# A change to a kernel

A Trainium2 kernel in raw Bass for eight cores. Each change is traced through the code before it is run; then its result is given, and at the end why.

## The inputs

From the reference program:

~~~python
kernel_name = 'mk_prb_d1_jaxref_4096_1995b4'
~~~

The reference program's inputs, by name, type and shape, before any split over the cores:

~~~text
L0_attn_x: float32 [1, 8192, 4096]
L0_attn_Wq: float32 [4096, 4096]
L0_attn_bq: float32 [4096]
L0_attn_Wk: float32 [4096, 4096]
L0_attn_bk: float32 [4096]
L0_attn_Wv: float32 [4096, 4096]
L0_attn_bv: float32 [4096]
L0_attn_bias_weight: float32 [16, 3]
L0_ffn_weight: float32 [4096, 4096]
~~~

## The kernel

This version passes the check below. Parts that the changes do not touch are left out, as marked.

~~~python
import contextlib
import math
import numpy as np
import ml_dtypes
import concourse.bass as bass
import concourse.mybir as mybir
F32 = mybir.dt.float32
BF16 = mybir.dt.bfloat16
A = mybir.AluOpType
AX = mybir.AxisListType.X
ACT = mybir.ActivationFunctionType
BF = ml_dtypes.bfloat16
L = 8192
DM = 4096
FS = 512
HD = 256
NM = 16
KCH = 32
NG = 8
NS = 16
MCN = 64
EPS = 1e-5
MAGIC = 12582912.0
KB = 1024
LA = 2
WSLOT = 12
TM = 3
def _build_tables():
# ... lines 29 to 32 left out
    C = np.zeros((n, n, n), dtype=np.float32)
# ... lines 34 to 49 left out
def host_constants():
    C, rev, met = _build_tables()
    biv = C[:, :, [4, 5, 6]]
    scale = 1.0 / math.sqrt(HD)
    bivf = np.ascontiguousarray(biv.transpose(2, 0, 1).reshape(3, 64)).astype(np.float32)
    rconst = np.tile(np.repeat(rev, 8)[None, :], (2, 1)).astype(np.float32)
    dconst = np.tile((scale * np.diag(rev * met)).reshape(1, 64), (2, 1)).astype(np.float32)
    return dict(bivf=bivf, rconst=rconst, dconst=dconst)
def build():
    nc = bass.Bass("TRN2", target_bir_lowering=False)
    d_x = nc.dram_tensor("x", [L, DM], F32, kind="ExternalInput").ap()
    d_xf = nc.dram_tensor("xf", [32, 4, 128, 2048], F32, kind="ExternalInput").ap()
    d_id = nc.dram_tensor("ident", [128, 128], BF16, kind="ExternalInput").ap()
    d_xsl = nc.dram_tensor("xsl", [L, FS], F32, kind="ExternalInput").ap()
    d_wq = nc.dram_tensor("wq", [NG, 128, 4, 512], F32, kind="ExternalInput").ap()
    d_wk = nc.dram_tensor("wk", [NG, 128, 4, FS], F32, kind="ExternalInput").ap()
    d_wv = nc.dram_tensor("wv", [NG, 128, 4, FS], F32, kind="ExternalInput").ap()
    d_wf = nc.dram_tensor("wf", [DM, DM], F32, kind="ExternalInput").ap()
    d_wfs = nc.dram_tensor("wfs", [NG, 128, 4, FS], F32, kind="ExternalInput").ap()
    d_bq = nc.dram_tensor("bq", [128, 4], F32, kind="ExternalInput").ap()
    d_bk = nc.dram_tensor("bk", [128, 4], F32, kind="ExternalInput").ap()
    d_bv = nc.dram_tensor("bv", [1, FS], F32, kind="ExternalInput").ap()
    d_bwT = nc.dram_tensor("bwT", [3, 2], F32, kind="ExternalInput").ap()
    d_bivf = nc.dram_tensor("bivf", [3, 64], F32, kind="ExternalInput").ap()
    d_rc = nc.dram_tensor("rconst", [2, 64], F32, kind="ExternalInput").ap()
    d_dc = nc.dram_tensor("dconst", [2, 64], F32, kind="ExternalInput").ap()
    d_out = nc.dram_tensor("out", [L, FS], F32, kind="ExternalOutput").ap()
    d_kscr = nc.dram_tensor("k_scr", [FS, L], BF16, kind="Internal").ap()
    d_qscr = nc.dram_tensor("q_scr", [FS, L], BF16, kind="Internal").ap()
    d_vscr = nc.dram_tensor("v_scr", [L, FS], BF16, kind="Internal").ap()
    d_rows = nc.dram_tensor("rows_scr", [3, L], F32, kind="Internal").ap()
    d_y0 = nc.dram_tensor("y0_scr", [L, HD], F32, kind="Internal").ap()
    ARENA_PP = 207 * KB + 512
    arena = nc.sbuf_tensor("arena", [128, ARENA_PP], mybir.dt.uint8).__enter__()
    base = nc.lookup_mloc(arena).addr
    def at(name, shape, dtype, off):
        end = off + int(np.prod(shape[1:])) * mybir.dt.size(dtype)
        assert end <= ARENA_PP, (name, end)
        return nc.alloc_sbuf_tensor_at(name, shape, dtype, offset=base + off)
    RA, RB, RC, RD, RE, RF = (0, 32 * KB, 64 * KB + 256, 96 * KB + 256, 128 * KB + 256, 160 * KB + 256)
    RG = RF + 32 * KB
    wkT = at("wkT", [128, KCH, FS], BF16, RA)
    wqT = at("wqT", [128, KCH, FS], BF16, RB)
    wvT = at("wvT", [128, KCH, FS], BF16, RC)
    K_res = at("Kres", [128, 2, L], BF16, RA)
# ... lines 95 to 103 left out
    firstb = [at(f"firstb{i}", [128, 2048], BF16, RC + 8 * KB * i) for i in range(4)]
    stg = at("stg", [128, 2048], BF16, RG)
    bc = at("bc", [128, 2, 512], F32, RG)
    c_id = at("c_id", [128, 128], BF16, RB + 32 * KB)
# ... lines 108 to 115 left out
    def sb(n, s, d):
        off = _pk[0]
        t = at(n, s, d, off)
        _pk[0] = off + ((int(np.prod(s[1:])) * mybir.dt.size(d) + 31) // 32) * 32
        return t
# ... lines 121 to 132 left out
    _pk[0] = RG + 12 * KB
    stat = sb("stat", [128, NM, 4, 4], F32)
    sx_all = sb("sx_all", [128, 64], F32)
    rmul = sb("rmul", [128, 64], F32)
    ones_b = sb("ones_b", [128, 128], BF16)
    c_T = sb("c_T", [128, 256], BF16)
    bkT = sb("bkT", [128, 4], F32)
    bqT = sb("bqT", [128, 4], F32)
    bqTb = sb("bqTb", [128, 4], BF16)
    bqe = sb("bqe", [128, 4], F32)
    c_eps = sb("c_eps", [128, 1], F32)
    nmx = sb("nmx", [128, 4, NM], F32)
    nqk = sb("nqk", [128, 2], F32)
    nsr = sb("nsr", [128, 2], F32)
    eb = sb("eb", [128, 1], F32)
    st_bn = sb("st_bn", [128, 48], F32)
    st_mv = sb("st_mv", [128, 8, 2], F32)
    st_sd = sb("st_sd", [128, 8], F32)
    mx2 = sb("mx2", [128, 2, 4], F32)
    mn2 = sb("mn2", [128, 2, 4], F32)
    prow = sb("prow", [128, 32], F32)
    c_bivf = at("c_bivf", [3, 64], F32, RA + 30 * KB)
    c_rc = at("c_rc", [2, 64], F32, RA + 30 * KB + 256)
    c_dc = at("c_dc", [2, 64], F32, RA + 30 * KB + 512)
    c_bwT = at("c_bwT", [3, 2], F32, RA + 30 * KB + 768)
    c_A = at("c_A", [2, 64], F32, RA + 31 * KB)
    c_Abf = at("c_Abf", [2, 64], BF16, RA + 31 * KB + 256)
    es = contextlib.ExitStack()
    pb = [es.enter_context(nc.psum_tensor(f"pb{i}", [128, 512], F32)) for i in range(8)]
    s_bank = (6, 4, 5)
    f_bank = (6, 7, 2, 3)
    t_bank = ((4, 5, 6), (0, 1), (6,))
    def sem(name):
        return es.enter_context(nc.semaphore(name))
    s_cst, s_abf, s_amm, s_tdma, s_ini = sem("CST"), sem("ABF"), sem("AMM"), sem("TDMA"), sem("INI")
    s_bqm, s_bqe = sem("BQM"), sem("BQE")
    s_ld = [sem(f"LD{i}") for i in range(4)]
    s_vself, s_aself, s_pself = sem("VSELF"), sem("ASELF"), sem("PSELF")
    s_wkc, s_wvc, s_wqc = sem("WKCAST"), sem("WVCAST"), sem("WQCAST")
    s_tf = [sem(f"TMFIRST{i}") for i in range(4)]
    s_wkl = [sem(f"WKLOAD{i}") for i in range(8)]
    s_wql = [sem(f"WQLOAD{i}") for i in range(8)]
    s_wvl = [sem(f"WVLOAD{i}") for i in range(8)]
    s_mv, s_sd = sem("MEANVAR"), sem("STDDEV")
    s_xnt = [sem(f"XNTOK{h}") for h in range(2)]
    s_tg, s_te = sem("TRGROUP"), sem("TREV")
    s_bs, s_rg = sem("BNHALF"), sem("RANGED")
    s_mean, s_rs = sem("MEANS"), sem("RSTDS")
    s_rowm, s_rowr, s_rowf = sem("MEANROW"), sem("RSTDROW"), sem("RMULROW")
    s_bcm, s_bcr, s_bc2 = sem("MEANBC"), sem("RSTDBC"), sem("FFNBC")
    s_xc, s_sc, s_rm = sem("CENTRED"), sem("SCALED"), sem("RMUL")
    s_fold = sem("FOLD")
    s_fev = [sem(f"FOLDEV{i}") for i in range(2)]
    s_pg, s_ev = sem("PROJGROUP"), sem("PROJEV")
    s_ob = [sem(f"OBSTORE{i}") for i in range(4)]
    s_sq, s_nm, s_nr = sem("SQUARE"), sem("NORMMM"), sem("NORMRED")
    s_pr, s_fr = sem("PROJROWS"), sem("FFNROWS")
    s_nq, s_nsq, s_eb = sem("NORMMAX"), sem("NORMSQRT"), sem("EXPBIAS")
    s_kc = [sem(f"KCHUNK{i}") for i in range(8)]
    s_vc = [sem(f"VCHUNK{i}") for i in range(8)]
    s_one = sem("VONES")
    s_q2 = [sem(f"Q2LD{i}") for i in range(2)]
# ... lines 195 to 212 left out
    def units_of(m):
        if m < 4:
            return range(16 + 5 * (m - 2), 21 + 5 * (m - 2))
        return range(26 + 4 * (m - 4), min(30 + 4 * (m - 4), 4 * NM))
    plan = {}
    for m in range(2, NM):
        tm = [("tm", u // 4, 2 * (u % 4) + h) for u in units_of(m) for h in range(2)] if m < NM - 2 else []
        fm = [("fm", m + 1, g) for g in range(8)] if m + 1 < NM else []
        if m == 2:
            order = tm[:8] + fm + tm[8:]
        elif m == 3:
            order = tm[:2] + [t for p in zip(fm, tm[2:6]) for t in p] + fm[4:] + tm[6:]
        else:
            order = [t for p in zip(fm, tm[:4]) for t in p] + fm[len(tm[:4]):] + tm[4:]
        plan[m] = order
        tiles += order
    pos = {t: n for n, t in enumerate(tiles)}
    def ring_free(t):
        if t[0] == "tm":
            u = 4 * t[1] + t[2] // 2
            if t[1] >= TM:
                return (s_rg, ranged(u)) if early_range(t[1], t[2] // 2) else (s_bs, 2 * u + t[2] % 2 + 1)
            return (s_xnt[1], u + 1) if t[2] % 2 else (s_tg, 8 * u + 8)
        if t[0] == "fm":
            return s_xc, 8 * (t[1] - TM) + t[2] + 1
        if t[0] == "wq":
            return s_wqc, t[2] + 1
        return s_wvc, t[2] + 1
    def landed(t):
        if t[0] == "tm" and t[1] == 0 and t[2] >= 4:
            return s_tf[t[2] - 4], 16
        if t[0] in ("wq", "wv"):
            return (s_wql if t[0] == "wq" else s_wvl)[t[2]], 16
        n = pos[t]
        return s_ld[n % 4], 16 * (n // 4 + 1 - (3 if t[1] else 0))
    def tm_tile(m, g):
        if m == 0 and g >= 4:
            return first[g - 4], firstb[g - 4]
        n = pos["tm", m, g]
        return ring[n % 4], ringb[n % 4]
    def wq_tile(g):
        return first[g - 4] if g >= 4 else ring[pos["wq", 0, g] % 4]
    def early_range(m, lc):
        return m >= 6 and lc >= 2
    def ranged(u):
        return sum(early_range(v // 4, v % 4) for v in range(u + 1))
# ... lines 259 to 268 left out
            per += [("wi", 0, g) for g in range(8)]
        if s > WSLOT:
            per += [("xi", 0, g) for g in range(8) if g // 4 == s - WSLOT - 1]
        tiles2.append(per)
    assert nwf == 64 and not late
    last_late = {m: max(g for per in tiles2 for k, m_, g in per if k == "tm" and m_ == m) for m in range(NM)}
    flat2 = [t for per in tiles2 for t in per]
    pos2 = {t: n for n, t in enumerate(flat2)}
    others = [t for t in flat2 if t[0] != "xi"]
    def ring2_free(t):
        if t[0] == "xi":
            return s_xit, 8 * t[1] + t[2] + 1
        return s_t2, others.index(t) + 1
    flat3 = [("xi", lt, g) for lt in range(1, NS) for g in range(8)]
    pos3 = {t: n for n, t in enumerate(flat3)}
    def norm_bank(m, j):
        return 7 if m == 1 else 6 + j % 2
    def tr_bank(m, t):
        if m == 1 and t >= 48:
            return 4 + t % 2
        return t_bank[m][t % len(t_bank[m])]
    def pv_done(i):
        s, mc = divmod(i, MCN)
        return (s_ac, 4 * (s + 1)) if mc >= MCN - 2 else (s_pv, 62 * s + mc + 1)
    def tile_src(t):
        kind, m, g = t
        if kind == "fm":
            return d_xf[2 * m + g % 2, g // 2]
        if kind == "xi":
            return d_xf[2 * m + g // 4, g % 4]
        if kind == "tm":
            r = (4 * m + g // 2) * 128
            return d_x[r:r + 128, (g % 2) * 2048:(g % 2 + 1) * 2048]
        if kind == "wf":
            return d_wf[(g // 2) * 128:(g // 2 + 1) * 128, (g % 2) * 2048:(g % 2 + 1) * 2048]
        return {"wk": d_wk, "wv": d_wv, "wq": d_wq, "wi": d_wfs}[kind][g].rearrange("p a b -> p (a b)")
    def chunks(t, width):
        return t[:].rearrange("p (a b) -> p a b", b=width)
    def load(e, t):
        n = pos[t]
        if n >= 4:
            e.wait_ge(*ring_free(tiles[n - 4]))
        e.dma_start(out=ring[n % 4][:], in_=tile_src(t)).then_inc(landed(t)[0], 16)
    def sync_prog(e):
# ... lines 313 to 324 left out
        def k_chunk(h, c):
            e.dma_start(out=K_res[:, :, c * 1024:(c + 1) * 1024],
                        in_=d_kscr[h * HD:(h + 1) * HD, c * 1024:(c + 1) * 1024].rearrange(
                            "(a p) t -> p a t", p=128)).then_inc(s_kc[c], 16)
        def v_chunk(h, c):
            e.dma_start(out=V_res[:, 8 * c:8 * c + 8, 0:HD],
                        in_=d_vscr[c * 1024:(c + 1) * 1024, h * HD:(h + 1) * HD].rearrange(
                            "(a p) f -> p a f", p=128)).then_inc(s_vc[c], 16)
        def q_load(s):
            h, lt = divmod(s, NS)
            e.dma_start(out=q2[s % 2][:], in_=d_qscr[h * HD:(h + 1) * HD, lt * 512:(lt + 1) * 512].rearrange(
                "(a p) t -> p a t", p=128)).then_inc(s_q2[s % 2], 16)
# ... lines 337 to 377 left out
        def y_load(lt, lc):
            r = lt * 512 + lc * 128
            if lt:
                e.wait_ge(s_out[lc], 16 * lt)
            e.wait_ge(s_yst[lc], 16 * (lt + 1))
            e.dma_start(out=yt[lc][:, 0:HD], in_=d_y0[r:r + 128, :]).then_inc(s_yl[lc], 16)
            e.dma_start(out=yt[lc][:, HD:FS], in_=d_xsl[r:r + 128, HD:FS]).then_inc(s_yl[lc], 16)
        def load3(t):
            n = pos3[t]
            if n >= 2:
                e.wait_ge(*ring2_free(flat3[n - 2]))
            e.dma_start(out=ring[n % 2][:], in_=tile_src(t)).then_inc(s_l3[n % 2], 16)
# ... lines 390 to 401 left out
        for lc in range(4):
            e.wait_ge(s_out[lc], 16 * NS)
    def vector_prog(e):
        nv = [0]
        def then_self(inst):
            nv[0] += 1
            inst.then_inc(s_vself, 1)
        def wait_self():
            e.wait_ge(s_vself, nv[0])
        e.memset(stat[:].rearrange("p a b c -> p (a b c)"), 0.0)
        e.memset(c_eps[:], EPS)
        e.memset(ones_b[:], 1.0)
        e.memset(c_T[:], 0.0).then_inc(s_ini, 1)
        def bilinear():
            e.wait_ge(s_cst, 16 * 7)
            e.wait_ge(s_amm, 1)
            then_self(e.tensor_mul(out=c_A[:], in0=pb[7][0:2, 0:64], in1=c_rc[:]))
            wait_self()
            then_self(e.tensor_add(out=c_A[:], in0=c_A[:], in1=c_dc[:]))
            then_self(e.tensor_copy(out=bqTb[:], in_=bqT[:]))
            wait_self()
            e.tensor_copy(out=c_Abf[:], in_=c_A[:]).then_inc(s_abf, 1)
        def range_half(src, g, last):
            then_self(e.reduce_max(out=mx2[:, g % 2, g // 2:g // 2 + 1], in_=src, axis=AX))
            e.tensor_reduce(out=mn2[:, g % 2, g // 2:g // 2 + 1], in_=src, axis=AX, op=A.min).then_inc(last, 1)
        def moments(m, lc):
            u = 4 * m + lc
            if u:
                e.wait_ge(s_mv, u)
            for h in range(2):
                e.wait_ge(*landed(("tm", m, 2 * lc + h)))
                src = tm_tile(m, 2 * lc + h)[0]
                for i in range(4):
                    j = h * 4 + i
                    inst = e.bn_stats(out=st_bn[:, j * 6:j * 6 + 6], in_=src[:, i * 512:(i + 1) * 512])
                    if i < 3:
                        then_self(inst)
                    else:
                        inst.then_inc(s_bs, 1)
            wait_self()
            e.wait_ge(s_bs, 2 * u + 2)
            if u >= 8:
                e.wait_ge(s_sd, u - 7)
            e.bn_aggr(out=st_mv[:, u % 8, :], in_=st_bn[:]).then_inc(s_mv, 1)
        def means(m, lc):
            u = 4 * m + lc
            e.wait_ge(s_mv, u + 1)
            e.tensor_copy(out=stat[:, m, 1, lc:lc + 1], in_=st_mv[:, u % 8, 0:1]).then_inc(s_mean, 1)
        def rstds(m, lc):
            u = 4 * m + lc
            e.wait_ge(s_sd, u + 1)
            e.reciprocal(out=stat[:, m, 0, lc:lc + 1], in_=st_sd[:, u % 8:u % 8 + 1]).then_inc(s_rs, 1)
        def spread(m, lc):
            if not early_range(m, lc):
                return
            for h in range(2):
                src = tm_tile(m, 2 * lc + h)[0][:]
                then_self(e.reduce_max(out=mx2[:, h, lc:lc + 1], in_=src, axis=AX))
                inst = e.tensor_reduce(out=mn2[:, h, lc:lc + 1], in_=src, axis=AX, op=A.min)
                if h == 0:
                    then_self(inst)
                else:
                    inst.then_inc(s_rg, 1)
            wait_self()
            e.wait_ge(s_rg, ranged(4 * m + lc))
            then_self(e.tensor_max(out=stat[:, m, 2, lc:lc + 1], in0=mx2[:, 0, lc:lc + 1], in1=mx2[:, 1, lc:lc + 1]))
            then_self(e.tensor_tensor(out=stat[:, m, 3, lc:lc + 1], in0=mn2[:, 0, lc:lc + 1],
                                      in1=mn2[:, 1, lc:lc + 1], op=A.min))
        def normed_tokens(m, lc):
            u = 4 * m + lc
            means(m, lc)
            rstds(m, lc)
            e.wait_ge(s_mean, u + 1)
            e.wait_ge(s_rs, u + 1)
            halves = tm_tile(m, 2 * lc), tm_tile(m, 2 * lc + 1)
            for h in range(2):
                if u:
                    e.wait_ge(s_tg, 8 * u - 4 + 4 * h)
                if h:
                    e.wait_ge(s_xnt[0], u + 1)
                e.tensor_scalar(out=halves[0][1][:] if h else stg[:], in0=halves[h][0][:],
                                scalar1=stat[:, m, 1, lc:lc + 1], scalar2=stat[:, m, 0, lc:lc + 1],
                                op0=A.subtract, op1=A.mult).then_inc(s_xnt[h], 1)
        def norm_max(m, j):
            e.wait_ge(s_nm, 4 * m + j + 1)
            e.reduce_max(out=nmx[:, j, m:m + 1], in_=pb[norm_bank(m, j)][:], axis=AX).then_inc(s_nr, 1)
        def centre(m, g):
            t = ring[pos["fm", m, g] % 4]
            p, part = g % 2, g // 2
            e.wait_ge(*landed(("fm", m, g)))
            if g == 0:
                e.wait_ge(s_bcm, 16 * (m - TM + 1))
                e.wait_ge(s_pg, 12 * (m - 1))
            e.tensor_tensor(out=xn[m % 2][:, 8 * part:8 * part + 8, 256 * p:256 * p + 256],
                            in0=chunks(t, 256), in1=bc[:, 1:2, 256 * p:256 * p + 256].broadcast_to([128, 8, 256]),
                            op=A.subtract).then_inc(s_xc, 1)
        def scale(m, r):
            n = 12 * m + r
            if r == 0:
                e.wait_ge(s_bcr, 16 * (m - TM + 1))
            e.wait_ge(s_pg, n + 1)
            e.tensor_tensor(out=pb[n % 6][:], in0=pb[n % 6][:], in1=bc[:, 0, :], op=A.mult).then_inc(s_sc, 1)
        def proj_rows(m):
            e.wait_ge(s_mean, min(4 * (m + 2) + 4, 4 * NM))
            if m > 1:
                e.wait_ge(s_rs, 16 if m == 2 else units_of(m - 1)[-1] + 1)
                e.wait_ge(s_rowr if m > 2 else s_rowm, 64 * (m - 2) if m > 2 else 64)
            wait_self()
            lo = min(m + 1, NM - 2)
            e.transpose(out=prow[:], in_=stat[:, lo:lo + 2, :, :].rearrange("p a b c -> p (a b c)")).then_inc(s_pr, 1)
        def unit_stats(u):
            moments(u // 4, u % 4)
            means(u // 4, u % 4)
            spread(u // 4, u % 4)
        for lc in range(4):
            moments(0, lc)
            normed_tokens(0, lc)
        bilinear()
        def wq_cast(g):
            e.wait_ge(*landed(("wq", 0, g)))
            if g == 0:
                e.wait_ge(s_wkc, 8)
            e.tensor_copy(out=wqb[g][:], in_=chunks(wq_tile(g), 512)).then_inc(s_wqc, 1)
        def fold_evict(k):
            e.wait_ge(s_fold, k + 1)
            e.tensor_copy(out=wqT[:, k, :], in_=pb[f_bank[k % 4]][:]).then_inc(s_fev[1], 1)
        for g in range(2):
            wq_cast(g)
        wq_cast(2)
        for g in range(8):
            if g + 3 < 8:
                wq_cast(g + 3)
            for k in range(4 * g + 1, 4 * g + 4, 2):
                fold_evict(k)
        for j in range(2):
            norm_max(0, j)
        for lc in range(4):
            moments(1, lc)
            normed_tokens(1, lc)
            if lc == 1:
                norm_max(0, 2)
                norm_max(0, 3)
        for lc in range(4):
            moments(2, lc)
            if lc > 1:
                norm_max(1, lc - 2)
            normed_tokens(2, lc)
        norm_max(1, 2)
        for lc in range(4):
# ... lines 551 to 553 left out
        for m in range(2, NM):
            todo = plan[m]
            for r in range(12):
# ... lines 557 to 561 left out
                if m >= TM and r < 8:
                    scale(m, r)
                if r == 1 and m > 2:
                    norm_max(m - 1, 3)
# ... lines 566 to 581 left out
        def normalise(s):
            h, lt = divmod(s, NS)
            for lc in range(4):
                e.wait_ge(s_ae, 4 * s + lc + 1)
                then_self(e.reciprocal(out=rec[:, lc:lc + 1], in_=accs[:, lc, HD:HD + 1]))
            for lc in range(4):
                dst = xs[lc][:] if h == 0 else yt[lc][:, HD:FS]
                if lc == 0:
                    wait_self()
                e.wait_ge(s_xb if h == 0 else s_y, 4 * lt + lc + 1)
                e.scalar_tensor_tensor(out=dst, in0=accs[:, lc, 0:HD], scalar=rec[:, lc:lc + 1], in1=dst,
                                       op0=A.mult, op1=A.add).then_inc(s_nrm, 1)
        def stats2_end(s):
            wait_self()
            mean, rstd = stat[:, s, 1, :], stat[:, s, 0, :]
            hi, lo = stat[:, s, 2, :], stat[:, s, 3, :]
            cols = slice(4 * s, 4 * s + 4)
            late = slice(0, 2) if early_range(s, 3) else slice(0, 4)
# ... lines 600 to 609 left out
            then_self(e.tensor_scalar(out=sx_all[:, cols], in0=tmpa[:], scalar1=1.0 / 127.0, scalar2=1e-8,
                                      op0=A.mult, op1=A.max))
            wait_self()
            then_self(e.reciprocal(out=tmpr[:], in_=sx_all[:, cols]))
            wait_self()
            e.tensor_mul(out=rmul[:, cols], in0=tmpr[:], in1=rstd).then_inc(s_rm, 1)
        def ffn_row_tiles(half):
            e.wait_ge(s_rm, 8 * half + 8)
            mean = nmx[:].rearrange("p a b -> p (a b)")[:, 32 * half:32 * half + 32]
            then_self(e.tensor_copy(out=mean.rearrange("p (a b) -> p a b", b=4),
                                    in_=stat[:, 8 * half:8 * half + 8, 1, :]))
            wait_self()
            e.transpose(out=frow[2 * half][:], in_=mean).then_inc(s_fr, 1)
            e.transpose(out=frow[2 * half + 1][:], in_=rmul[:, 32 * half:32 * half + 32]).then_inc(s_fr, 1)
        def weight_mean():
            e.wait_ge(*ring2_free(("wf", 0, 63)))
            e.reduce_sum(out=wft[:], in_=wfp[:], axis=AX).then_inc(s_wfs, 1)
        def weight_scale():
            e.wait_ge(s_wfm, 1)
            then_self(e.tensor_scalar_mul(out=s_wcol[:], in0=pb[7][:, 0:1], scalar1=1.0 / (DM * DM)))
            wait_self()
            then_self(e.tensor_scalar_add(out=r_wcol[:], in0=s_wcol[:], scalar1=1e-8))
            wait_self()
            then_self(e.reciprocal(out=r_wcol[:], in_=r_wcol[:]))
            wait_self()
        def wi_group(t, g):
            then_self(e.tensor_scalar(out=t, in0=t, scalar1=r_wcol[:], scalar2=1.0,
                                      op0=A.mult, op1=A.min))
            wait_self()
            then_self(e.tensor_scalar(out=t, in0=t, scalar1=-1.0, scalar2=MAGIC, op0=A.max, op1=A.add))
            wait_self()
            e.tensor_scalar(out=wiT[:, 4 * g:4 * g + 4, :], in0=t, scalar1=MAGIC, scalar2=None,
                            op0=A.subtract).then_inc(s_t2, 1)
        def xi_tile(t, lt, g):
# ... lines 644 to 648 left out
            wait_self()
            then_self(e.tensor_tensor(out=x_, in0=x_, in1=bc[:, 1:2, cols].broadcast_to([128, 8, 256]), op=A.mult))
            wait_self()
            if lt == 1 and g == 0:
# ... lines 653 to 658 left out
        for s in range(NS):
            if s == WSLOT:
                weight_scale()
            for k, t in enumerate(tiles2[s]):
                n = pos2[t]
                src = ring[n % 3][:]
                e.wait_ge(s_l2[n % 3], 16 * (n // 3 + 1))
                if t[0] == "tm":
                    range_half(src, t[2], s_t2)
                elif t[0] == "wf":
                    e.tensor_reduce(out=wfp[:, t[2]:t[2] + 1], in_=src, axis=AX, op=A.add,
                                    apply_absolute_value=True).then_inc(s_t2, 1)
                elif t[0] == "wi":
# ... lines 672 to 686 left out
        def xi_next(lt, g):
            n = pos3["xi", lt, g]
            e.wait_ge(s_l3[n % 2], 16 * (n // 2 + 1))
            xi_tile(ring[n % 2], lt, g)
        def ffn_out(lt, lc):
            n = 4 * lt + lc
            e.wait_ge(s_ff, n + 1)
            e.wait_ge(s_yb, n + 1)
            e.scalar_tensor_tensor(out=yt[lc][:], in0=pb[7][:], scalar=sx_all[:, n:n + 1], in1=yt[lc][:],
                                   op0=A.mult, op1=A.add).then_inc(s_y, 1)
        for lt in range(NS):
            normalise(NS + lt - 1)
# ... lines 699 to 704 left out
    def scalar_prog(e):
        def std(m, lc):
            u = 4 * m + lc
            e.wait_ge(s_mv, u + 1)
            if u >= 8:
                e.wait_ge(s_rs, u - 7)
            e.activation(out=st_sd[:, u % 8:u % 8 + 1], in_=st_mv[:, u % 8, 1:2], func=ACT.Sqrt, bias=c_eps[:]).then_inc(s_sd, 1)
        def evict(m, r):
            n = 12 * m + r
            sl = n % 4
            if m >= TM and r < 8:
                e.wait_ge(s_sc, 8 * (m - TM) + r + 1)
            else:
                e.wait_ge(s_pg, n + 1)
            if m >= TM and r == 8:
                e.wait_ge(s_rs, 4 * m + 4)
            if n >= 4:
                e.wait_ge(s_ob[sl], 16 * (n // 4))
            src = pb[n % 6][:]
            if r < 8:
                b = (bkT if r < 4 else bqe)[:, r % 4:r % 4 + 1]
                e.activation(out=ob[sl][:], in_=src, func=ACT.Identity, bias=b).then_inc(s_ev, 1)
                k = 8 * m + r
                if k >= 4:
                    e.wait_ge(s_nm, k // 2 - 1)
                e.activation(out=sq[r % 4][:], in_=src, func=ACT.Square, bias=b).then_inc(s_sq, 1)
            elif m < TM:
                e.copy(out=ob[sl][:], in_=src).then_inc(s_ev, 1)
            else:
                e.activation(out=ob[sl][:], in_=src, func=ACT.Copy,
                             scale=stat[:, m, 0, r - 8:r - 7]).then_inc(s_ev, 1)
            e.wait_ge(s_ev, n + 1)
            if r < 8:
                scr = d_kscr if r < 4 else d_qscr
                dst = scr[(r % 4) * 128:(r % 4 + 1) * 128, m * 512:(m + 1) * 512]
            else:
                dst = d_vscr[m * 512 + (r - 8) * 128:m * 512 + (r - 7) * 128, :]
            e.dma_start(out=dst, in_=ob[sl][:]).then_inc(s_ob[sl], 16)
        def wk_cast(g):
            e.wait_ge(s_wkl[g], 16)
            if g == 7:
                e.wait_ge(s_tdma, 16 * 32)
            e.copy(out=wkT[:, 4 * g:4 * g + 4, :], in_=chunks(wkl[g], 512)).then_inc(s_wkc, 1)
        def tr_evict(m, lc):
            for q in range(8):
                t = 8 * (4 * m + lc) + q
                e.wait_ge(s_tg, t + 1)
                e.copy(out=xn[m % 2][:, 4 * q:4 * q + 4, lc * 128:(lc + 1) * 128],
                       in_=pb[tr_bank(m, t)][:].rearrange("p (a b) -> p a b", b=128)).then_inc(s_te, 1)
        for lc in range(4):
            std(0, lc)
            tr_evict(0, lc)
        for g in range(8):
            wk_cast(g)
        for r in range(4):
            evict(0, r)
        e.wait_ge(s_bqm, 1)
        e.copy(out=bqe[:], in_=pb[7][:, 0:4]).then_inc(s_bqe, 1)
        def wv_cast(g):
            e.wait_ge(*landed(("wv", 0, g)))
            if g == 0:
                e.wait_ge(s_wqc, 8)
            e.copy(out=wvT[:, 4 * g:4 * g + 4, :], in_=chunks(ring[pos["wv", 0, g] % 4], 512)).then_inc(s_wvc, 1)
        for k in range(0, 32, 2):
            e.wait_ge(s_fold, k + 1)
            e.copy(out=wqT[:, k, :], in_=pb[f_bank[k % 4]][:]).then_inc(s_fev[0], 1)
            if k >= 18 and k % 4 == 2:
                wv_cast((k - 18) // 4)
        e.wait_ge(s_bqe, 1)
        for r in range(4, 8):
            evict(0, r)
            wv_cast(r)
        for lc in range(2):
            std(1, lc)
            tr_evict(1, lc)
        for r in range(8, 12):
            evict(0, r)
        for lc in range(2, 4):
            std(1, lc)
            tr_evict(1, lc)
        std(2, 0)
        std(2, 1)
        for r in range(4):
            evict(1, r)
        for lc in range(4):
# ... lines 790 to 794 left out
        for m in range(2, NM):
            prior = range(4 * TM, 4 * TM + 4) if m == 2 else list(units_of(m - 1))[2:] if m < NM - 1 else ()
            now = list(units_of(m))[:2] if m < NM - 2 else ()
            for r in range(12):
                if r == 11 and m == NM - 1:
                    e.wait_ge(s_nq, 1)
                    e.activation(out=nsr[:], in_=nqk[:], func=ACT.Sqrt).then_inc(s_nsq, 1)
                evict(m, r)
                for u in prior if r == 3 else now[:1] if r == 5 else now[1:] if r == 8 else ():
                    std(u // 4, u % 4)
        e.wait_ge(s_eb, 1)
        def acc_evict(s):
            for lc in range(4):
                e.wait_ge(s_ac, 4 * s + lc + 1)
                if s:
                    e.wait_ge(s_nrm, 4 * (s - 1) + lc + 1)
                else:
                    e.wait_ge(s_ob[lc], 16 * 48)
                e.copy(out=accs[:, lc, :], in_=pb[lc][:, 0:HD + 1]).then_inc(s_ae, 1)
        for i in range(2 * NS * MCN):
            s, mc = divmod(i, MCN)
            e.wait_ge(s_sr, i + 1)
            if i >= 4:
                e.wait_ge(*pv_done(i - 4))
            e.activation(out=expS[i % 4][:], in_=pb[s_bank[i % 3]][:], func=ACT.Exp, bias=eb[:]).then_inc(s_ex, 1)
            if mc == 0 and s:
                acc_evict(s - 1)
        acc_evict(2 * NS - 1)
    def tensor_prog(e):
        e.wait_ge(s_cst, 16 * 7)
        e.matmul(pb[7][0:2, 0:64], c_bwT[:], c_bivf[:], start=True, stop=True).then_inc(s_amm, 1)
        def bias_mm():
            e.wait_ge(s_tdma, 16 * 32)
            e.wait_ge(s_abf, 1)
            for j in range(4):
                inst = e.matmul(pb[7][:, j:j + 1], c_T[:, (j // 2) * 128:(j // 2 + 1) * 128], bqTb[:, j:j + 1],
                                start=True, stop=True)
            inst.then_inc(s_bqm, 1)
        def bank_free(n):
            if n >= 6:
                e.wait_ge(s_ev, n - 5)
                k = n - 6
                m, r = divmod(k, 12)
                if r < 8:
                    e.wait_ge(s_sq, 8 * m + r + 1)
        def proj_group(m, r, w, k):
            n = 12 * m + r
            c = r % 4
            cols = slice(c * 128, (c + 1) * 128)
            x_ = xn[m % 2]
            if r < 8:
                lhs, rhs = w[:, k, cols], x_[:, k, :]
            else:
                lhs, rhs = x_[:, k, cols], w[:, k, :]
            return e.matmul(pb[n % 6][:], lhs, rhs, start=(k == 0), stop=(k == KCH - 1))
        def streamed(m, r0, w, ready):
            for r in range(r0, r0 + 4):
                bank_free(12 * m + r)
            for g in range(8):
                ready(g)
                for k in range(4 * g, 4 * g + 4):
                    for r in range(r0, r0 + 4):
                        inst = proj_group(m, r, w, k)
                        if k == KCH - 1:
                            inst.then_inc(s_pg, 1)
        def transpose_group(m, t):
            u, q = divmod(t, 8)
            h = q // 4
            if q % 4 == 0:
                e.wait_ge(s_xnt[h], u + 1)
            prior = t - len(t_bank[m])
            if prior >= 0:
                e.wait_ge(s_te, prior + 1)
            if t == 32:
                e.wait_ge(s_ev, 8)
                e.wait_ge(s_sq, 8)
            if t in (48, 49):
                e.wait_ge(s_ev, 11 + t - 48)
            if t == 64:
                e.wait_ge(s_nr, 4)
            src = tm_tile(m, 2 * (u % 4))[1] if h else stg
            for j in range(4):
                f = 4 * (q % 4) + j
                inst = e.matmul(pb[tr_bank(m, t)][:, j * 128:(j + 1) * 128], src[:, f * 128:(f + 1) * 128], c_id[:],
                                start=(j == 0), stop=(j == 3))
            inst.then_inc(s_tg, 1)
        def transpose_unit(m, lc):
            for q in range(8):
                transpose_group(m, 8 * (4 * m + lc) + q)
        def by_group(m, r, w):
            bank_free(12 * m + r)
            for k in range(KCH):
                if m == 1 and r % 2 == 0 and k % 4 == 0:
                    transpose_group(2, 8 * (8 + r // 2 - 2) + k // 4)
                if m >= TM and r == 0 and k % 8 == 0:
                    e.wait_ge(s_xc, 8 * (m - TM) + 2 * (k // 8) + 2)
                inst = proj_group(m, r, w, k)
            inst.then_inc(s_pg, 1)
        def norm_mm(m, j):
            q = 4 * m + j
            e.wait_ge(s_sq, 2 * q + 2)
            if q >= 2:
                e.wait_ge(s_nr, q - 1)
            if m == 1:
                e.wait_ge(s_nr, q)
            if q == 8:
                e.wait_ge(s_te, 96)
            for i in range(2):
                inst = e.matmul(pb[norm_bank(m, j)][:], ones_b[:], sq[(2 * j + i) % 4][:], start=(i == 0),
                                stop=(i == 1))
            inst.then_inc(s_nm, 1)
        def fold(g):
            e.wait_ge(s_wqc, g + 1)
            for kk in range(4):
                k = 4 * g + kk
                if k >= 4:
                    e.wait_ge(s_fev[k % 2], (k - 4) // 2 + 1)
                if k == 1:
                    e.wait_ge(s_bqe, 1)
                if k == 2:
                    e.wait_ge(s_ev, 3)
                    e.wait_ge(s_sq, 3)
                if k == 3:
                    e.wait_ge(s_ev, 4)
                    e.wait_ge(s_sq, 4)
                for oc in range(4):
                    inst = e.matmul(pb[f_bank[k % 4]][:, oc * 128:(oc + 1) * 128],
                                    wqb[g][:, oc, kk * 128:(kk + 1) * 128],
                                    c_T[:, (oc // 2) * 128:(oc // 2 + 1) * 128],
                                    start=(oc == 0), stop=(oc == 3))
                inst.then_inc(s_fold, 1)
        def tokens_ready(m):
            e.wait_ge(s_te, 32 * (m + 1))
        def k_halves(m):
            for r in range(4):
                bank_free(12 * m + r)
            for hf in range(2):
                for lc in range(2 * hf, 4 * hf):
                    transpose_unit(m, lc)
                e.wait_ge(s_te, 32 * m + 16 * hf + 16)
                cols = slice(hf * 256, (hf + 1) * 256)
                for r in range(4):
                    for k in range(KCH):
                        inst = e.matmul(pb[(12 * m + r) % 6][:, cols], wkT[:, k, r * 128:(r + 1) * 128],
                                        xn[m % 2][:, k, cols], start=(hf == 0 and k == 0),
                                        stop=(hf == 1 and k == KCH - 1))
                    if hf == 1:
                        inst.then_inc(s_pg, 1)
        def k_ready0(g):
            e.wait_ge(s_wkc, g + 1)
        def q_ready0(g):
            if g + 2 < 8:
                fold(g + 2)
            for i in range(2):
                e.wait_ge(s_fev[i], 2 * (g + 1))
        def v_ready0(g):
            e.wait_ge(s_wvc, g + 1)
            if g in (4, 6):
                norm_mm(0, g // 2)
            if g in (5, 7):
                transpose_unit(1, g // 2 - 2)
        for m in range(NM):
            if m == 0:
                for lc in range(4):
                    transpose_unit(0, lc)
                tokens_ready(0)
                streamed(0, 0, wkT, k_ready0)
                bias_mm()
                fold(0)
                fold(1)
                streamed(0, 4, wqT, q_ready0)
                norm_mm(0, 0)
                norm_mm(0, 1)
                streamed(0, 8, wvT, v_ready0)
            else:
                if m == 1:
                    k_halves(1)
                elif m == 2:
                    tokens_ready(2)
                for r in range(4 if m == 1 else 0, 12):
                    by_group(m, r, (wkT, wqT, wvT)[r // 4])
                    if r in (4, 6, 8, 10):
                        norm_mm(m, r // 2 - 2)
        def qk(i):
            s, mc = divmod(i, MCN)
            if mc == 0:
                e.wait_ge(s_q2[s % 2], 16 * (s // 2 + 1))
# ... lines 982 to 985 left out
            if i == 1:
                e.wait_ge(s_ev, 12 * NM)
            if i >= 3:
                e.wait_ge(s_ex, i - 2)
            for d in range(2):
                inst = e.matmul(pb[s_bank[i % 3]][:], K_res[:, d, mc * 128:(mc + 1) * 128], q2[s % 2][:, d, :],
                                start=(d == 0), stop=(d == 1))
            inst.then_inc(s_sr, 1)
        def pv_wait(i):
            s, mc = divmod(i, MCN)
            e.wait_ge(s_ex, i + 1)
            if i == 0:
                e.wait_ge(s_one, 1)
            if s in (0, NS) and mc % 8 == 0:
                e.wait_ge(s_vc[mc // 8], 16 * (s // NS + 1))
        def pv_one(i, lc):
            mc = i % MCN
            return e.matmul(pb[lc][:, 0:HD + 1], expS[i % 4][:, lc * 128:(lc + 1) * 128], V_res[:, mc, 0:HD + 1],
                            start=(mc == 0), stop=(mc == MCN - 1))
        def pv(i):
            s, mc = divmod(i, MCN)
            pv_wait(i)
            for lc in range(4):
                if mc == 0 and s:
                    e.wait_ge(s_ae, 4 * (s - 1) + lc + 1)
                inst = pv_one(i, lc)
            inst.then_inc(s_pv, 1)
        def pv_last(i):
            pv_wait(i)
            pv_wait(i + 1)
            for lc in range(4):
                pv_one(i, lc)
                pv_one(i + 1, lc).then_inc(s_ac, 1)
        def ffn(lt, lc):
            n = 4 * lt + lc
            if n == 0:
                e.wait_ge(*ring2_free(("wi", 0, 7)))
            e.wait_ge(s_xit, 8 * lt + 4 * (lc // 2) + 4)
            if n:
                e.wait_ge(s_y, n)
            for k in range(KCH):
                inst = e.matmul(pb[7][:], xi[lt % 2][:, k, lc * 128:(lc + 1) * 128], wiT[:, k, :],
                                start=(k == 0), stop=(k == KCH - 1))
            inst.then_inc(s_ff, 1)
        NI = 2 * NS * MCN
        for i in range(LA):
            qk(i)
        for i in range(NI):
            s, mc = divmod(i, MCN)
            if i == WSLOT * MCN:
                e.wait_ge(s_wfs, 1)
                e.matmul(pb[7][:, 0:1], ones_f[:], wft[:], start=True, stop=True).then_inc(s_wfm, 1)
            if s >= NS and mc % 16 == 0:
                ffn(s - NS, mc // 16)
            if i + LA < NI:
                qk(i + LA)
            if mc < MCN - 2:
                pv(i)
            elif mc == MCN - 1:
                pv_last(i - 1)
    def gpsimd_prog(e):
        for dst, src in ((c_bwT, d_bwT), (c_bivf, d_bivf), (c_rc, d_rc), (c_dc, d_dc), (bkT, d_bk), (bqT, d_bq),
                         (c_id, d_id)):
            e.dma_start(out=dst[:], in_=src).then_inc(s_cst, 16)
        e.wait_ge(*landed(("tm", 0, 5)))
        for g in range(8):
            e.dma_start(out=wkl[g][:], in_=tile_src(("wk", 0, g))).then_inc(s_wkl[g], 16)
        for g in range(4):
            load(e, ("wq", 0, g))
        for g in range(4, 8):
            e.wait_ge(*((s_xnt[1], g // 2 + 1) if g % 2 else (s_tg, 8 * (g // 2) + 8)))
            e.dma_start(out=first[g - 4][:], in_=tile_src(("wq", 0, g))).then_inc(s_wql[g], 16)
        for g in range(8):
            load(e, ("wv", 0, g))
        def row_store(k, m, col, done):
            for b in range(4):
                e.dma_start(out=d_rows[k, m * 512:(m + 1) * 512].rearrange("(c b i) -> b c i", b=4, i=32)[b],
                            in_=prow[32 * b + col:32 * b + col + 4, :]).then_inc(done, 16)
        def row_load(k, m, done, landed_at, there):
            e.wait_ge(done, landed_at)
            e.dma_start(out=bc[:, k, :], in_=d_rows[k, m * 512:(m + 1) * 512].rearrange(
                "(a b) -> a b", a=1).partition_broadcast(128)).then_inc(there, 16)
        e.wait_ge(s_pr, 1)
        row_store(1, TM, 20, s_rowm)
        e.wait_ge(s_tg, 32 * TM)
        row_load(1, TM, s_rowm, 64, s_bcm)
        for m in range(2, NM - 1):
            e.wait_ge(s_pr, m)
# ... lines 1074 to 1087 left out
        def y0_store(s):
            for lc in range(4):
                r = s * 512 + lc * 128
                e.wait_ge(s_nrm, 4 * s + lc + 1)
                e.dma_start(out=d_y0[r:r + 128, :], in_=xs[lc][:]).then_inc(s_yst[lc], 16)
        def ffn_row_store(half):
            e.wait_ge(s_fr, 2 * half + 2)
            for k in range(2):
                for b in range(4):
                    e.dma_start(out=d_rows[1 + k, 4096 * half:4096 * half + 4096].rearrange(
                        "(x b i) -> b x i", b=4, i=32)[b],
                                in_=frow[2 * half + k][32 * b:32 * b + 32, :]).then_inc(s_rowf, 16)
        def ffn_rows(lt):
            e.wait_ge(s_rowf, 128 * (lt // 8 + 1))
            if lt:
                e.wait_ge(s_xit, 8 * lt)
            e.dma_start(out=bc[:], in_=d_rows[1:3, lt * 512:(lt + 1) * 512].partition_broadcast(128)
                        ).then_inc(s_bc2, 16)
# ... lines 1106 to 1114 left out
        def out_store(lt, lc):
            n = 4 * lt + lc
            r = lt * 512 + lc * 128
            e.wait_ge(s_nrm, 64 + n + 1)
            e.dma_start(out=d_out[r:r + 128, :], in_=yt[lc][:]).then_inc(s_out[lc], 16)
        def y_bias(lt, lc):
            e.wait_ge(s_yl[lc], 32 * (lt + 1))
            e.tensor_tensor(out=yt[lc][:, HD:FS], in0=yt[lc][:, HD:FS], in1=bv_bc[:, HD:FS],
                            op=A.add).then_inc(s_yb, 1)
# ... lines 1124 to 1133 left out
        for lc in range(4):
# ... lines 1135 to 1153 left out
    def by_feature(w):
        return np.ascontiguousarray(w.T.reshape(NG, 4, 128, FS).transpose(0, 2, 1, 3))
# ... lines 1156 to 1178 left out
def assemble(results):
    return np.concatenate([np.asarray(r["out"]) for r in results],
                          axis=1).reshape(1, L, DM)
from concourse.bass_utils import run_bass_kernel_spmd
_NC_CACHE = {}
def kernel(**inputs):
    maps = make_in_maps(inputs, ncore=8)
    if "nc" not in _NC_CACHE:
        _NC_CACHE["nc"] = build()
    nc = _NC_CACHE["nc"]
    res = run_bass_kernel_spmd(nc, maps, core_ids=list(range(8)))
    return assemble(res.results)
~~~

## The check

Each version is built for the chip and then run in the instruction-level simulator with its race detector on. The run must end, and the outputs must be finite and agree with the reference within bounds. A version can fail by a data race, a semaphore race, a deadlock, NaN or inf, wrong values, a read of memory that it has not written, or a refusal by the build. The simulator fills memory that was never written with NaN and refuses most reads of bytes that still belong to an earlier tile.

## Change 1, to the kernel above

~~~diff
--- before.py
+++ after.py
@@ -151,6 +151,7 @@
     mx2 = sb("mx2", [128, 2, 4], F32)
     mn2 = sb("mn2", [128, 2, 4], F32)
     prow = sb("prow", [128, 32], F32)
+    nmr = sb("nmr", [128, 4], F32)
     c_bivf = at("c_bivf", [3, 64], F32, RA + 30 * KB)
     c_rc = at("c_rc", [2, 64], F32, RA + 30 * KB + 256)
     c_dc = at("c_dc", [2, 64], F32, RA + 30 * KB + 512)
@@ -174,6 +175,7 @@
     s_wql = [sem(f"WQLOAD{i}") for i in range(8)]
     s_wvl = [sem(f"WVLOAD{i}") for i in range(8)]
     s_mv, s_sd = sem("MEANVAR"), sem("STDDEV")
+    s_nmr = sem("MEANOVERSTD")
     s_xnt = [sem(f"XNTOK{h}") for h in range(2)]
     s_tg, s_te = sem("TRGROUP"), sem("TREV")
     s_bs, s_rg = sem("BNHALF"), sem("RANGED")
@@ -232,6 +234,8 @@
             u = 4 * t[1] + t[2] // 2
             if t[1] >= TM:
                 return (s_rg, ranged(u)) if early_range(t[1], t[2] // 2) else (s_bs, 2 * u + t[2] % 2 + 1)
+            if t[1] == 0:
+                return (s_tg, 8 * u + 8) if t[2] % 2 else (s_xnt[0], u + 1)
             return (s_xnt[1], u + 1) if t[2] % 2 else (s_tg, 8 * u + 8)
         if t[0] == "fm":
             return s_xc, 8 * (t[1] - TM) + t[2] + 1
@@ -283,6 +287,8 @@
     pos3 = {t: n for n, t in enumerate(flat3)}
     def norm_bank(m, j):
         return 7 if m == 1 else 6 + j % 2
+    def fold_bank(k):
+        return f_bank[k % 2 if k < 8 else k % 4]
     def tr_bank(m, t):
         if m == 1 and t >= 48:
             return 4 + t % 2
@@ -474,7 +480,10 @@
             e.wait_ge(s_mean, u + 1)
             e.wait_ge(s_rs, u + 1)
             halves = tm_tile(m, 2 * lc), tm_tile(m, 2 * lc + 1)
-            for h in range(2):
+            if m == 0:
+                e.scalar_tensor_tensor(out=nmr[:, lc:lc + 1], in0=stat[:, m, 1, lc:lc + 1], scalar=-1.0,
+                                       in1=stat[:, m, 0, lc:lc + 1], op0=A.mult, op1=A.mult).then_inc(s_nmr, 1)
+            for h in range(1 if m == 0 else 2):
                 if u:
                     e.wait_ge(s_tg, 8 * u - 4 + 4 * h)
                 if h:
@@ -516,19 +525,27 @@
         for lc in range(4):
             moments(0, lc)
             normed_tokens(0, lc)
-        bilinear()
+            if lc == 0:
+                bilinear()
         def wq_cast(g):
             e.wait_ge(*landed(("wq", 0, g)))
-            if g == 0:
-                e.wait_ge(s_wkc, 8)
+            e.wait_ge(s_wkc, g // 2 + 1)
             e.tensor_copy(out=wqb[g][:], in_=chunks(wq_tile(g), 512)).then_inc(s_wqc, 1)
         def fold_evict(k):
             e.wait_ge(s_fold, k + 1)
-            e.tensor_copy(out=wqT[:, k, :], in_=pb[f_bank[k % 4]][:]).then_inc(s_fev[1], 1)
-        for g in range(2):
-            wq_cast(g)
+            e.tensor_copy(out=wqT[:, k, :], in_=pb[fold_bank(k)][:]).then_inc(s_fev[1], 1)
+        wq_cast(0)
+        wq_cast(1)
+        e.wait_ge(s_wkc, 5)
+        fold_evict(1)
+        fold_evict(3)
         wq_cast(2)
-        for g in range(8):
+        fold_evict(5)
+        fold_evict(7)
+        e.wait_ge(s_wkc, 8)
+        wq_cast(3)
+        wq_cast(4)
+        for g in range(2, 8):
             if g + 3 < 8:
                 wq_cast(g + 3)
             for k in range(4 * g + 1, 4 * g + 4, 2):
@@ -745,29 +762,43 @@
             if g == 7:
                 e.wait_ge(s_tdma, 16 * 32)
             e.copy(out=wkT[:, 4 * g:4 * g + 4, :], in_=chunks(wkl[g], 512)).then_inc(s_wkc, 1)
+        def fold_evict(k):
+            e.wait_ge(s_fold, k + 1)
+            e.copy(out=wqT[:, k, :], in_=pb[fold_bank(k)][:]).then_inc(s_fev[0], 1)
         def tr_evict(m, lc):
             for q in range(8):
                 t = 8 * (4 * m + lc) + q
                 e.wait_ge(s_tg, t + 1)
                 e.copy(out=xn[m % 2][:, 4 * q:4 * q + 4, lc * 128:(lc + 1) * 128],
                        in_=pb[tr_bank(m, t)][:].rearrange("p (a b) -> p a b", b=128)).then_inc(s_te, 1)
+        def second_half(lc):
+            e.wait_ge(s_nmr, lc + 1)
+            src, dst = tm_tile(0, 2 * lc + 1)
+            e.activation(out=dst[:], in_=src[:], func=ACT.Identity, bias=nmr[:, lc:lc + 1],
+                         scale=stat[:, 0, 0, lc:lc + 1]).then_inc(s_xnt[1], 1)
         for lc in range(4):
             std(0, lc)
+            second_half(lc)
             tr_evict(0, lc)
-        for g in range(8):
+        for g in range(4):
             wk_cast(g)
+        e.wait_ge(s_bqm, 1)
+        e.copy(out=bqe[:], in_=pb[7][:, 0:4]).then_inc(s_bqe, 1)
+        for g in range(4, 8):
+            wk_cast(g)
+            if g >= 6:
+                fold_evict(2 * g - 12)
+        fold_evict(4)
+        fold_evict(6)
         for r in range(4):
             evict(0, r)
-        e.wait_ge(s_bqm, 1)
-        e.copy(out=bqe[:], in_=pb[7][:, 0:4]).then_inc(s_bqe, 1)
         def wv_cast(g):
             e.wait_ge(*landed(("wv", 0, g)))
             if g == 0:
                 e.wait_ge(s_wqc, 8)
             e.copy(out=wvT[:, 4 * g:4 * g + 4, :], in_=chunks(ring[pos["wv", 0, g] % 4], 512)).then_inc(s_wvc, 1)
-        for k in range(0, 32, 2):
-            e.wait_ge(s_fold, k + 1)
-            e.copy(out=wqT[:, k, :], in_=pb[f_bank[k % 4]][:]).then_inc(s_fev[0], 1)
+        for k in range(8, 32, 2):
+            fold_evict(k)
             if k >= 18 and k % 4 == 2:
                 wv_cast((k - 18) // 4)
         e.wait_ge(s_bqe, 1)
@@ -872,7 +903,7 @@
                 e.wait_ge(s_ev, 11 + t - 48)
             if t == 64:
                 e.wait_ge(s_nr, 4)
-            src = tm_tile(m, 2 * (u % 4))[1] if h else stg
+            src = tm_tile(m, 2 * (u % 4) + (m == 0))[1] if h else stg
             for j in range(4):
                 f = 4 * (q % 4) + j
                 inst = e.matmul(pb[tr_bank(m, t)][:, j * 128:(j + 1) * 128], src[:, f * 128:(f + 1) * 128], c_id[:],
@@ -903,22 +934,22 @@
                 inst = e.matmul(pb[norm_bank(m, j)][:], ones_b[:], sq[(2 * j + i) % 4][:], start=(i == 0),
                                 stop=(i == 1))
             inst.then_inc(s_nm, 1)
-        def fold(g):
-            e.wait_ge(s_wqc, g + 1)
-            for kk in range(4):
-                k = 4 * g + kk
-                if k >= 4:
-                    e.wait_ge(s_fev[k % 2], (k - 4) // 2 + 1)
+        def fold(ks):
+            for k in ks:
+                g, kk = divmod(k, 4)
+                e.wait_ge(s_wqc, g + 1)
+                prior = k - 2 if k < 10 else 0 if k < 12 else k - 4
+                if prior > 0 or k == 2:
+                    e.wait_ge(s_fev[k % 2], prior // 2 + 1)
+                if k == 0:
+                    e.wait_ge(s_te, 32)
                 if k == 1:
                     e.wait_ge(s_bqe, 1)
-                if k == 2:
-                    e.wait_ge(s_ev, 3)
-                    e.wait_ge(s_sq, 3)
-                if k == 3:
-                    e.wait_ge(s_ev, 4)
-                    e.wait_ge(s_sq, 4)
+                if k in (10, 11):
+                    e.wait_ge(s_ev, k - 7)
+                    e.wait_ge(s_sq, k - 7)
                 for oc in range(4):
-                    inst = e.matmul(pb[f_bank[k % 4]][:, oc * 128:(oc + 1) * 128],
+                    inst = e.matmul(pb[fold_bank(k)][:, oc * 128:(oc + 1) * 128],
                                     wqb[g][:, oc, kk * 128:(kk + 1) * 128],
                                     c_T[:, (oc // 2) * 128:(oc // 2 + 1) * 128],
                                     start=(oc == 0), stop=(oc == 3))
@@ -941,10 +972,14 @@
                     if hf == 1:
                         inst.then_inc(s_pg, 1)
         def k_ready0(g):
+            if g == 3:
+                bias_mm()
+            if g >= 5:
+                fold(range(2 * g - 10, 2 * g - 8))
             e.wait_ge(s_wkc, g + 1)
         def q_ready0(g):
-            if g + 2 < 8:
-                fold(g + 2)
+            if 0 < g < 7:
+                fold(range(4 * g + 4, 4 * g + 8))
             for i in range(2):
                 e.wait_ge(s_fev[i], 2 * (g + 1))
         def v_ready0(g):
@@ -959,9 +994,7 @@
                     transpose_unit(0, lc)
                 tokens_ready(0)
                 streamed(0, 0, wkT, k_ready0)
-                bias_mm()
-                fold(0)
-                fold(1)
+                fold(range(6, 8))
                 streamed(0, 4, wqT, q_ready0)
                 norm_mm(0, 0)
                 norm_mm(0, 1)
@@ -1053,7 +1086,7 @@
         for g in range(4):
             load(e, ("wq", 0, g))
         for g in range(4, 8):
-            e.wait_ge(*((s_xnt[1], g // 2 + 1) if g % 2 else (s_tg, 8 * (g // 2) + 8)))
+            e.wait_ge(*((s_tg, 8 * (g // 2) + 8) if g % 2 else (s_xnt[0], g // 2 + 1)))
             e.dma_start(out=first[g - 4][:], in_=tile_src(("wq", 0, g))).then_inc(s_wql[g], 16)
         for g in range(8):
             load(e, ("wv", 0, g))
~~~

### Trace

1. The hunks, in order.
 - `nmr`, [128,4] F32, is packed after `prow`.
 - Semaphore `s_nmr` is added.
 - `ring_free` for "tm" with m == 0: even tiles now free on `s_xnt[0]`, odd ones on `s_tg`.
 - `fold_bank(k)`: `f_bank[k % 2]` for k < 8, else `f_bank[k % 4]`.
 - `normed_tokens(0, lc)` computes `nmr` and only the h = 0 half.
 - `bilinear()` moves to after lc == 0; `wq_cast` waits `s_wkc` at g // 2 + 1; vector folds are re-ordered.
 - Scalar gains `second_half` and `fold_evict`; the `bqe` copy and the first even folds move among the wk casts.
 - `transpose_group` reads the odd tile's bf16 buffer for m == 0.
 - `fold(ks)`, `k_ready0`, `q_ready0` and the main loop place `bias_mm` and the folds inside the streams.
 - GpSimd's wq loads 4..7 swap their waits.

2. Space. The pack starts at RG + 12 KB = 209152; `ARENA_PP` is 212480, leaving 3328 bytes. stat 1024, sx_all, rmul and ones_b 768, c_T 512 make 2304. bkT, bqT, bqTb, bqe and c_eps add 160 (2464); nmx 256 (2720); nqk, nsr and eb 96 (2816). st_bn 192, st_mv 64 and st_sd 32 give 3104; mx2 and mn2 64, prow 128 give 3296. `nmr` ends at 3312, within 3328. No later printed `sb` call exists.

3. `nmr` operands. The vector instruction reads SBUF columns of `stat` with immediate -1.0, after `e.wait_ge(s_mean, u + 1)` and `e.wait_ge(s_rs, u + 1)`. Scalar waits `s_nmr` lc + 1 and computes rstd·x − mean·rstd, the same value as the subtract-multiply. The Trainium skill on ScalarE gives func(scale·in + bias) with [128,1] pointers, so the operands are legal. The source landing was waited for by `moments`, ahead of `nmr` in the chain.

4. Does `second_half` overwrite its own source? `dst` is the bf16 buffer of the same odd tile. The definitions of `ring`, `ringb` and `first` are left out, but the 8 KB stride of 4 KB `firstb` and the old wait on `s_xnt[0]` suggest overlay. With overlay at the same start, element i is written at byte 2i and read at 4i, so each write only falls on elements already streamed. The 2-port hazard that the Trainium skill gives for overlapping operands concerns VectorE, not ScalarE. The bn_stats reads finished before `s_bs`, hence before `s_mv`, `s_sd`, `s_rs` and `s_nmr`. Nothing conflicts in either layout.

5. Who reads that buffer? `tm_tile(m, 2 * (u % 4) + (m == 0))[1]` gives 1, 3, 5, 7 for u = 0..3, matching `2 * lc + 1`; m ≥ 1 keeps the even index. Transposes q = 4..7 wait `s_xnt[1]` u + 1. So odd tiles are free at `s_tg` 8u + 8, and even tiles once `stg` is written (`s_xnt[0]` u + 1). `load(wq 0)` waits xnt0 ≥ 1, wq 1 tg ≥ 8, wq 4 xnt0 ≥ 3, wq 7 tg ≥ 32. All right.

6. `s_xnt[1]` now has two incrementing engines. Can vector's fifth increment mix with scalar's four? For u = 4, h = 1, vector waits `s_tg` 32, which follows unit 3's transposes, which waited `s_xnt[1]` ≥ 4. The increments are ordered. `stg` reuse: u = 1 waits tg 4, the four first-half groups of unit 0. Closed.

7. First-loop progress. Vector: moments(0,0), mean, rstd (needs std(0,0)), nmr, stg, then bilinear, which needs the seven constant loads and `s_amm`, issued first on the tensor engine. Scalar: std(0,0), second_half(0), tr_evict(0,0), std(0,1). None waits for a later instruction. `bilinear` reads bank 7 while transposes use 4, 5, 6.

8. Bank 7 sequence. `bias_mm` at g = 3 waits `s_tdma` 512 and `s_abf` 1, so the bilinear read of bank 7 is over. Scalar copies after `s_bqm`; fold k = 1 waits `s_bqe`. The 32 c_T transfers are in a left-out part of sync_prog; `s_abf` only arrives earlier than before.

9. Stream (0,0) by hand. Scalar casts wk 0..3 with no tensor dependence, so tensor passes g = 0..2, runs `bias_mm`, and scalar copies bqe and casts 4, 5, 6. Tensor g = 5: folds 0, 1 need `s_wqc` 1, for which vector needs only `s_wkc` 1 and the load. g = 6: fold 2 needs fev0 ≥ 1 (scalar's fold_evict(0), after cast 6), fold 3 needs fev1 ≥ 1; then `s_wkc` 7 is met. g = 7: folds 4, 5 need fev 2 each; scalar gives fold_evict(2) after cast 7, vector fold_evict(3). Then fold 6 needs fev0 ≥ 3 and fold 7 fev1 ≥ 3: scalar fold_evict(4), vector fold_evict(5) after wq_cast(2). No cycle.

10. Banks and waits of `fold`. k = 0..7 alternate 6, 7, away from open groups in 0..3. k = 8 (bank 6) waits fev0 ≥ 4, evicting fold 6; k = 9 fev1 ≥ 4. k = 10, 11 use banks 2, 3 and wait `s_ev`, `s_sq` 3 and 4, the evictions of r = 2, 3. k = 12 waits fev0 ≥ 5 (fold 8), k = 31 fev1 ≥ 14 (fold 27). Stream (0,4) uses banks 4, 5, 0, 1; bank_free(6), (7) wait for evict(0,0), (0,1), which scalar reaches after fold_evict(6), already issued. Bank collisions are excluded.

11. `q_ready0`: g = 0 needs fev 2 each; g = 1 issues folds 8..11; g = 6 issues 28..31; g = 7 waits 16 each. Vector casts 3, 4 then 5 before evicting 9, 11; 7 before 17, 19. Scalar's wv_cast(0), after fold 18, waits `s_wqc` 8, which vector reaches after evicting 15. Progress holds.

12. Does writing `wqb` or `wqT` early hit unread wk staging? Old `wq_cast(0)` waited `s_wkc` 8, so some overlay exists; the placements are left out. Sizes agree with two 4 KB `wqb` per 8 KB `wkl` and the g // 2 + 1 wait, and `s_wkc` 5 then 8 fits wkl[4] under wqT k = 0..7. On scalar, casts 4..6 precede fold_evict(0) in its strict FIFO queue, and the tensor engine saw `s_wkc` 5 before fold 0. No printed line contradicts this, though it cannot be proved here.

13. RA constants: `wk_cast(7)` keeps its `s_tdma` wait before covering c_Abf; groups 0..6 stop at 28 KB. `bqe` still precedes evict(0,4).

14. The riskiest access is the early `wqb` and `wqT` write over wk staging, held by `e.wait_ge(s_wkc, g // 2 + 1)` and `e.wait_ge(s_wkc, 5)`. Next is the in-place activation. Printed lines show no fault; the forecast is a pass, with the unseen layout as the remaining doubt.

Verdict before the run: it passes the check (chance of passing: 86 in 100).

### Result

The version passed the check. It also gave the right result on a Trainium2 chip.

## Why change 1 passed

A near version read memory that it had not written, or went out of bounds:

~~~text
RuntimeError: Attempt to read data for sbuf tensor ringb0_73 (id: 37) accessed memory that's potentially conflicting with
  - ring0_69 (line 88, 
~~~

From that version to this one:

~~~diff
--- before.py
+++ after.py
@@ -235,4 +235,6 @@
             if t[1] >= TM:
                 return (s_rg, ranged(u)) if early_range(t[1], t[2] // 2) else (s_bs, 2 * u + t[2] % 2 + 1)
+            if t[1] == 0:
+                return (s_tg, 8 * u + 8) if t[2] % 2 else (s_xnt[0], u + 1)
             return (s_xnt[1], u + 1) if t[2] % 2 else (s_tg, 8 * u + 8)
         if t[0] == "fm":
@@ -902,5 +904,5 @@
             if t == 64:
                 e.wait_ge(s_nr, 4)
-            src = tm_tile(m, 2 * (u % 4))[1] if h else stg
+            src = tm_tile(m, 2 * (u % 4) + (m == 0))[1] if h else stg
             for j in range(4):
                 f = 4 * (q % 4) + j
@@ -1085,5 +1087,5 @@
             load(e, ("wq", 0, g))
         for g in range(4, 8):
-            e.wait_ge(*((s_xnt[1], g // 2 + 1) if g % 2 else (s_tg, 8 * (g // 2) + 8)))
+            e.wait_ge(*((s_tg, 8 * (g // 2) + 8) if g % 2 else (s_xnt[0], g // 2 + 1)))
             e.dma_start(out=first[g - 4][:], in_=tile_src(("wq", 0, g))).then_inc(s_wql[g], 16)
         for g in range(8):
~~~

The place most likely to break is the new writer of unit lc's second half in block 0. ScalarE's `second_half` writes the bf16 view of the odd tile, `src, dst = tm_tile(0, 2 * lc + 1)`, while the first half goes to `stg`. Three places must follow that move, and they are the three hunks between the versions. `transpose_group` must read the odd buffer, `tm_tile(m, 2 * (u % 4) + (m == 0))[1]`. An odd slot may be refilled only after the transposes, `s_tg` at 8u + 8. An even slot may be refilled once `stg` is written, `s_xnt[0]` at u + 1. `ring_free` states this for ring slots and the wq 4..7 waits for `first`.

The near version kept the old three. Its transposes read the even buffer, which nothing writes as bf16 in block 0. The message fits: a read of `ringb0` whose bytes belong to `ring0`. The only printed reads of a bf16 ring view are the transposes. The head of the tile order is left out, but the printed waits fit tile 0, the even tile of unit 0, in slot 0. Its old waits also released odd slots at `s_xnt[1]`, which would be too early once the transposes read those slots; the message does not show that, and it was not run alone.

The rule that the code imposes is that reader and release waits follow the buffer written; the refusal itself comes from the message.

The trace in hindsight. The forecast was right. Step 5 decided it: reader index 1, 3, 5, 7 against writer `2 * lc + 1`, and the swapped release waits. Step 2 recounts to 3312 of 3328 bytes for the printed packing. Steps 4 and 12 rested on left-out layouts, the overlay of `ring` with `ringb` and of `wqb` and `wqT` with wk staging. The near message confirms that `ringb0` shares bytes with `ring0`; the pass settles the rest for this run, and the chip run gave the right result.

To carry over. When a change moves which buffer a value is written into, check that the reader's index and every wait that releases the old or the new buffer for refill moved with it.
